# A change to a kernel

A Trainium2 kernel in raw Bass. Each change is traced through the code before it is run; then its result is given, and at the end why.

## The inputs

The reference program's inputs, by name, type and shape:

~~~text
x: float32 [2, 1024, 256]
ctx_1024: float32 [2, 77, 256]
fside_1x16xSxS2_0: float32 [1, 16, 1024, 77]
mask_BxS2_bk0: bool [2, 77]
g_xattn: float32 [4]
g_ffn: float32 [4]
L0_xattn_Wq: float32 [256, 256]
L0_xattn_bq: float32 [256]
L0_xattn_Wk: float32 [256, 256]
L0_xattn_bk: float32 [256]
L0_xattn_Wv: float32 [256, 256]
L0_xattn_bv: float32 [256]
L0_xattn_Wp: float32 [256, 256]
L0_xattn_bp: float32 [256]
L0_ffn_W_fc: float32 [1024, 256]
L0_ffn_b_fc: float32 [1024]
L0_ffn_A_fc: float32 [16, 256]
L0_ffn_B_fc: float32 [1024, 16]
L0_ffn_W_proj: float32 [256, 1024]
L0_ffn_b_proj: float32 [256]
L0_ffn_A_proj: float32 [16, 1024]
L0_ffn_B_proj: float32 [256, 16]
L1_xattn_W_a: float32 [256, 256]
L1_xattn_W_p: float32 [100, 256]
L1_xattn_V_p: float32 [1, 100]
L1_ffn_ln_g: float32 [256]
L1_ffn_ln_b: float32 [256]
L1_ffn_w_qkv_l: float32 [256, 1536]
L1_ffn_w_out_l: float32 [512, 256]
L1_ffn_null_q: float32 [256]
L1_ffn_rt_q: float32 [1, 256]
L1_ffn_rt_kv: float32 [1, 256]
L1_ffn_rms_g: float32 [256]
L1_ffn_w_q_h: float32 [256, 512]
L1_ffn_w_kv_h: float32 [256, 8, 128]
L1_ffn_null_kv: float32 [2, 8, 64]
L1_ffn_w_out_h: float32 [512, 256]
L2_xattn_w_sim: float32 [768]
L2_xattn_b_sim: float32 [1]
L2_xattn_W_qv: float32 [1024, 256]
L2_xattn_b_qv: float32 [256]
L2_ffn_wf: float32 [256, 256]
L2_ffn_uf: float32 [256, 256]
L2_ffn_bf: float32 [256]
L2_ffn_wi: float32 [256, 256]
L2_ffn_ui: float32 [256, 256]
L2_ffn_bi: float32 [256]
L2_ffn_wc: float32 [256, 256]
L2_ffn_uc: float32 [256, 256]
L2_ffn_bc: float32 [256]
L2_ffn_wo: float32 [256, 256]
L2_ffn_uo: float32 [256, 256]
L2_ffn_bo: float32 [256]
L2_ffn_in_c: float32 [256]
L3_xattn_q_w: float32 [256, 256]
L3_xattn_q_b: float32 [256]
L3_xattn_k_w: float32 [256, 256]
L3_xattn_k_b: float32 [256]
L3_xattn_v_w: float32 [256, 256]
L3_xattn_v_b: float32 [256]
L3_xattn_o_w: float32 [256, 256]
L3_xattn_o_b: float32 [256]
L3_ffn_gate_w: float32 [16, 256]
L3_ffn_w1: float32 [16, 256, 128]
L3_ffn_w3: float32 [16, 256, 128]
L3_ffn_w2: float32 [16, 128, 256]
~~~

## The kernel

This version passes the check below. Parts that the changes do not touch are left out, as marked.

~~~python
from contextlib import ExitStack
import numpy as np
import concourse.bass as bass
from concourse import mybir
F32 = mybir.dt.float32
BF16 = mybir.dt.bfloat16
U8 = mybir.dt.uint8
ALU = mybir.AluOpType
ACT = mybir.ActivationFunctionType
AX = mybir.AxisListType
P = 128
B, S, D = 2, 1024, 256
NT = B * S // P
HT = S // P
DC = D // P
SC = 77
H16, HD16 = 16, 16
HPC = P // HD16
HB32 = 32
HPG = P // HB32
SK = {"A": SC + 1, "G": SC}
# ... lines 22 to 33 left out
NEG = -1e30
MAGIC = 12582912.0
PACKS = {
    "const": [("ident", P), ("headmask", HPC), ("ones", P), ("before", P), ("slots", NKV)],
# ... lines 38 to 45 left out
    "G": [("wq", DC * D), ("wk", DC * D), ("wv", DC * D), ("wp", DC * D), ("bq", DC), ("bk", DC)],
    "H": [("gate", DC * NE)],
}
ROWS = {"A": [("bv", D), ("bp", D)], "B": [("bproj", D)], "D": [("rtq", D), ("rtkv", D), ("nullq", D), ("nv", HDH)],
        "E": [("bqv", D), ("bsim", 1)], "F": [("bo", D)], "G": [("bv", D), ("bp", D)]}
LOADS = {"A": 32, "B": 32 + 16 * 16, "C": 16, "D": 32, "E": 32, "F": 32, "G": 32, "H": 96}
# ... lines 52 to 57 left out
class Chain:
    def __init__(self, eng, sem):
        self.eng, self.sem, self.base, self.k, self.i, self.per = eng, sem, 0, 0, None, 0
    def link(self, ins):
        ins.then_inc(self.sem, 1)
        self.k += 1
        if self.i is None:
            self.eng.wait_ge(self.sem, self.base + self.k)
        else:
            self.eng.wait_ge(self.sem, self.i * self.per + (self.base + self.k))
    def follow(self, ins):
        ins.then_inc(self.sem, 1)
        self.k += 1
        self.eng.wait_ge(self.sem, self.base + self.k - 1)
    def loose(self, ins):
        ins.then_inc(self.sem, 1)
# ... lines 74 to 82 left out
def nth(i, per, k):
    return i * per + (k + 1)
TOTALS = {
    "xn_ready": {"A": 16, "B": 16, "C": 16, "D": 16, "E": 16, "F": 16, "G": 16, "H": 16},
    "xT_ps": {"A": 8, "B": 8, "C": 8, "D": 16, "E": 8, "F": 8, "G": 8, "H": 8},
    "xT_ready": {"A": 8, "B": 8, "C": 8, "D": 16, "E": 8, "F": 8, "G": 8, "H": 8},
    "x_new": {"A": 16, "B": 16, "C": 16, "D": 16, "E": 16, "F": 16, "G": 16, "H": 16},
    "y_ps": {"A": 16, "B": 16, "C": 16, "D": 16, "E": 16, "F": 8, "G": 16, "H": 16},
    "var": {"A": 1, "B": 1, "C": 1, "Dx": 1, "Dh": 1, "E": 1, "F": 1, "G": 1, "H": 1},
    "std": {"A": 1, "B": 1, "C": 1, "Dx": 1, "Dh": 1, "E": 1, "F": 1, "G": 1, "H": 1},
    "q_ps": {"A": 8, "G": 8},
    "q_ready": {"A": 8, "G": 8},
    "s_ps": {"A": 32, "C": 10, "D": 32, "E": 8, "G": 32},
    "p_ready": {"A": 32, "D": 32, "G": 32},
    "pT_ps": {"A": 32, "D": 32, "G": 32},
    "pT_ready": {"A": 32, "D": 32, "G": 32},
    "o_ps": {"A": 32, "D": 32, "G": 32},
    "on_ready": {"A": 32, "D": 32, "G": 32},
# ... lines 101 to 103 left out
    "kv_ps": {"A": 1, "G": 1},
    "kv_ready": {"A": 1, "G": 1},
    "sub_ready": {"A": 32, "G": 32},
}
def done(layer, name):
    total = 0
    for each, count in TOTALS[name].items():
        if each == layer:
            return total
        total += count
def build(nc, ins, out):
    ctx = ExitStack()
    with ctx:
        def sb(name, shape, dt=F32):
            return ctx.enter_context(nc.sbuf_tensor(name, shape, dt))
        sems = {}
        def sem(name):
            if name not in sems:
                sems[name] = ctx.enter_context(nc.semaphore(name))
            return sems[name]
        x = sb("x", [P, NT, D])
        hall = sb("hall", [P, NT, D])
        work = sb("work", [P, 9216])
        stats = sb("stats", [P, NT, 6])
        mean = sb("mean", [P, NT, 1])
        rstd = sb("rstd", [P, NT, 1])
        small = sb("small", [P, 512])
        gates = sb("gates", [P, 8])
        ctxT = sb("ctxT", [P, DC, B * SC])
# ... lines 133 to 139 stand in the diff
        for name in ("A", "B", "lora"):
            n = columns(PACKS[name])[1]
            place[name] = big[:, at_big:at_big + n]
            at_big += n
        for name in ("G", "H"):
# ... lines 145 to 152 stand in the diff
            packs[name] = place[name] if name in place else sb(f"pack_{name}", [P, n])
            pk[name] = {k: packs[name][:, a:b] for k, (a, b) in cols.items()}
        rows, rw = {}, {}
        for name, pack in ROWS.items():
            cols, n = columns(pack)
            rows[name] = sb(f"rows_{name}", [P, n])
# ... lines 159 to 177 left out
        hall_rows = nc.dram_tensor("hall_rows", (B * S, D), F32, kind="Internal").ap()
        NJ = B * S * TOP // P + NE
        expert_rows = nc.dram_tensor("expert_rows", (NJ * P, D), F32, kind="Internal").ap()
        score_rows = nc.dram_tensor("score_rows", (2 * B * HT, P), F32, kind="Internal").ap()
# ... lines 182 to 189 stand in the diff
        A = carve([("xn", (B, D)), ("xnT", (DC, B * P)), ("qT", (DC, B * P)), ("sub", (2, HPC * SC)),
                   ("p", (2, HPC * (SC + 1))), ("pT", (2, HPC * P)), ("oT", (B, DC * P)), ("tmp", (B, D)),
                   ("mx", (2, HPC)), ("den", (2, P)), ("em", (NU, HPC))])
        S_BANK = [0, 2]
        XT_BANK, Q_BANK, PT_BANK = 6, 5, 6
        O_REG, DEN_REG = ps[:, 4, 0:P], ps[:, 4, D:D + P]
        Y_REG = ps[:, 5, 0:D]
        def weights_of(L, u):
            return A["p"][:, u % 2, 0:HPC * SK[L]].rearrange("p (h s) -> p h s", h=HPC)
        def s_psum(u):
# ... lines 200 to 216 stand in the diff
            pe.wait_ge(sem("const_in"), 96)
            pe.wait_ge(sem(f"{L}_in"), LOADS[L])
            for c in range(DC):
                for ci in range(DC):
# ... lines 221 to 236 left out
            def queries(n):
                pe.wait_ge(s("xT_ready"), nth(n, 1, 0) + done(L, "xT_ready"))
                if n >= 2:
                    pe.wait_ge(s("x_new"), nth(n - 2, B, 0) + done(L, "x_new"))
# ... lines 241 to 246 left out
            def scores(i, u):
                b, c = UNITS[u]
                if u == 0:
                    pe.wait_ge(s("q_ready"), nth(i, 1, 0) + done(L, "q_ready"))
                if i or u >= 2:
                    pe.wait_ge(s("sub_ready"), nth(i, NU, u - 2) + done(L, "sub_ready"))
# ... lines 253 to 262 stand in the diff
                if u == 0:
                    pe.wait_ge(s("xT_ready"), min(i + 2, HT) + done(L, "xT_ready"))
                if i or u:
                    pe.wait_ge(s("pT_ready"), nth(i, NU, u - 1) + done(L, "pT_ready"))
                for h in range(HPC):
# ... lines 268 to 270 left out
            def weigh_v(i, u):
# ... lines 272 to 275 left out
                for half in (0, D):
                    for g in range(2):
                        for j in range(HPG):
                            h = 2 * j + g
                            lhsT = KV["count"][0:SK[L], b, g, :] if half else KV["vpad"][0:SK[L], b, c * HPC + h, :]
# ... lines 281 to 284 left out
            def project(i, b):
# ... lines 286 to 288 left out
                if i or b:
                    pe.wait_ge(s("x_new"), nth(i, B, b - 1) + done(L, "x_new"))
# ... lines 291 to 324 left out
        def heads16_act(act, L):
# ... lines 326 to 329 left out
            def exps(i, u):
# ... lines 331 to 334 left out
                sub = A["sub"][:, u % 2, :].rearrange("p (h s) -> p h s", h=HPC)
# ... lines 336 to 360 left out
        def finish(t, y, bias, gate, tmp, done):
            if bias is not None:
                chain_dve.link(nc.vector.tensor_tensor(tmp, y, bias, ALU.add))
                y = tmp
            chain_dve.link(nc.vector.scalar_tensor_tensor(out=x[:, t, :], in0=y, scalar=gates[:, gate:gate + 1], in1=x[:, t, :],
                                         op0=ALU.mult, op1=ALU.add))
            nc.vector.bn_stats(stats[:, t, :], x[:, t, :]).then_inc(done, 1)
        def heads16_dve(dve, L):
            link = chain_dve.link
# ... lines 370 to 372 left out
            dve.wait_ge(sem("const_in"), 96)
# ... lines 374 to 382 left out
            for c in range(DC):
                for b in range(B):
                    link(ve.scalar_tensor_tensor(
                        out=KV["kbd"][:, c, b, :].rearrange("p (h s) -> p h s", h=HPC),
                        in0=ps[:, c, b * SC:(b + 1) * SC].rearrange("p (o s) -> p o s", o=1).to_broadcast([P, HPC, SC]),
                        scalar=w["bk"][:, c:c + 1], in1=hm.rearrange("p (h o) -> p h o", o=1).to_broadcast([P, HPC, SC]),
                        op0=ALU.add, op1=ALU.mult))
# ... lines 390 to 399 stand in the diff
                link(ve.memset(KV["count"][0:SK[L], :, g, g * HD16:(g + 1) * HD16], 1.0))
            pairs = lambda v: v.rearrange("p (j g e) -> p j g e", g=2, e=HD16)
            for b in range(B):
                for g in range(2):
                    link(ve.tensor_tensor(KV["vpad"][0:SC, b].rearrange("p (j g) e -> p j g e", g=2)[:, :, g, g * HD16:(g + 1) * HD16],
# ... lines 405 to 411 stand in the diff
                dve.wait_ge(s("q_ps"), nth(n, 1, 0) + done(L, "q_ps"))
                for c in range(DC):
                    q = ve.tensor_scalar(A["qT"][:, c, :], ps[:, Q_BANK, c * D:(c + 1) * D], w["bq"][:, c:c + 1],
                                         HD16 ** -0.5, ALU.add, ALU.mult)
# ... lines 416 to 419 left out
            def shift(n, u):
                b, c = UNITS[u]
                m = A["mx"][:, u % 2, :]
                dve.wait_ge(s("s_ps"), nth(n, NU, u) + done(L, "s_ps"))
                if n or u >= 2:
                    dve.wait_ge(s("p_ready"), nth(n, NU, u - 2) + done(L, "p_ready"))
# ... lines 426 to 437 stand in the diff
                link(ve.tensor_reduce(m.rearrange("p (k h) -> p k h", k=2), src, AX.X, ALU.max))
                ve.tensor_tensor(quad(A["sub"][:, u % 2, :]), src,
                                 m.rearrange("p (k h o) -> p k h o", k=2, o=1).to_broadcast([P, 2, 4, SC]),
                                 ALU.subtract).then_inc(s("sub_ready"), 1)
            def normalise(n, u):
                b, c = UNITS[u]
# ... lines 444 to 454 stand in the diff
                finish(n + b * HT, Y_REG, rw[L]["bp"], {"A": 0, "G": 3}[L], A["tmp"][:, b, :], s("x_new"))
            take_q(0)
            normed(1)
            shift(0, 0)
# ... lines 459 to 483 left out
        def norm_dve(dve, L):
            link, ve = chain_dve.link, nc.vector
            m0, m1, v0, v1 = (stats[:, :, k] for k in (1, 4, 2, 5))
            half, t1 = small[:, 256:256 + NT], small[:, 272:272 + NT]
# ... lines 488 to 495 left out
            link(ve.reciprocal(rstd[:, :, 0], rstd[:, :, 0]))
# ... lines 497 to 502 left out
        def ffn_max_dve(dve):
            dve.wait_ge(sem("B_in"), LOADS["B"])
            for k, name in enumerate(("fc", "proj")):
                nc.vector.tensor_reduce(small[:, 300 + k:301 + k], pk["B"][name], AX.X, ALU.max,
                                        apply_absolute_value=True).then_inc(sem("B_absmax"), 1)
        def ffn_setup_pool(pool):
# ... lines 509 to 511 left out
            for k in range(2):
                mxa, scale = (small[:, c + k:c + k + 1] for c in (304, 302))
                pool.wait_ge(sem("B_absmax"), k + 1)
                chain.link(gp.partition_all_reduce(mxa, small[:, 300 + k:301 + k], P, bass.bass_isa.ReduceOp.max))
                gp.tensor_scalar(scale, mxa, 1.0 / 127.0, 0.0, ALU.mult, ALU.add).then_inc(sem("B_scale"), 1)
                pool.wait_ge(sem("B_scale"), k + 1)
            for k, name in enumerate(("fc", "proj")):
                w, q = pk["B"][name], quant
                scale, inv = (small[:, c + k:c + k + 1] for c in (302, 306))
                pool.wait_ge(sem("B_inv"), k + 1)
                chain.link(gp.tensor_scalar(q, w, inv, MAGIC, ALU.mult, ALU.add))
                chain.link(gp.tensor_scalar(q, q, -MAGIC, 1.0, ALU.add, ALU.mult))
                chain.link(gp.tensor_scalar(q, q, 127.0, -128.0, ALU.min, ALU.max))
                chain.link(gp.tensor_scalar(q, q, scale, 0.0, ALU.mult, ALU.add))
                chain.link(gp.tensor_tensor(q, q, w, ALU.subtract))
# ... lines 527 to 532 stand in the diff
        def ffn_setup_dve(dve):
            dve.wait_ge(sem("B_quantised"), 2)
            for k, name in enumerate(("fc", "proj")):
                w = pk["B"][name]
                src = ps[:, 4 * k:4 * k + 4, :].rearrange("p k n -> p (k n)")
# ... lines 538 to 540 left out
        def ffn_pe(pe):
            w, lo = pk["B"], pk["lora"]
            pe.wait_ge(sem("B_in"), LOADS["B"])
            pe.wait_ge(sem("x_new"), NT + done("A", "x_new"))
# ... lines 545 to 561 left out
            def pair(n, more, first=False):
# ... lines 563 to 574 left out
                for b in range(B):
                    pe.wait_ge(sem("x_new"), nth(n, B, b) - B + done("B", "x_new"))
# ... lines 577 to 584 left out
            with pe.Fori(1, HT - 1) as i:
                pair(i, True)
            pair(HT - 1, False)
        def ffn_act(act):
# ... lines 589 to 595 left out
                                         bias=pk["B"]["bfc"][:, f:f + 1]).then_inc(sem("B_h_ready"), 1)
# ... lines 597 to 599 left out
            with act.Fori(0, HT - 1) as i:
                pair(i, True)
            pair(HT - 1, False)
        def ffn_dve(dve):
# ... lines 604 to 608 left out
            def pair(n, more):
# ... lines 610 to 612 left out
                for b in range(B):
                    dve.wait_ge(sem("y_ps"), nth(n, B, b) + done("B", "y_ps"))
                    finish(n + b * HT, ps[:, 5 + b, 0:D], rw["B"]["bproj"], 4, BW["tmp"][:, b, :], sem("x_new"))
            normed(0)
            ffn_setup_dve(dve)
            with dve.Fori(0, HT - 1) as i:
                chain_dve.begin(i, 4)
                pair(i, True)
            chain_dve.end(HT - 1)
# ... lines 622 to 624 left out
        CW = carve([("xn", (2, B, D)), ("xnT", (2, DC, B * P)), ("hidT", (B * P,)), ("keys", (DC, B * SC)), ("score", (CG, B, CN, SC)),
                    ("step", (CT, SC + 1)), ("count", (CT, SC)), ("e", (CG, CT, SC)), ("dist", (CG, CT, SC)), ("aT", (2, 4 * P)),
                    ("ez", (CG, B, CN)), ("pos", (5, CT)), ("edge", (SC + 1,))])
        CW["waT"] = CW["aT"].rearrange("p a b -> p (a b)")[:, 0:DC * D].rearrange("p (c n) -> p c n", c=DC)
        def local_pe(pe):
# ... lines 630 to 674 left out
            def weigh(g, r):
                pe.wait_ge(sem("aT_ready"), 2 * g + r + 1 + done("C", "aT_ready"))
                if g:
                    pe.wait_ge(sem("x_new"), 4 * (r + 1) + done("C", "x_new"))
# ... lines 679 to 735 left out
        def local_dve(dve):
            link, ve = chain_dve.link, nc.vector
            pos = CW["pos"]
            iota = pk["C"]["iota"].rearrange("p (o s) -> p o s", o=1).to_broadcast([P, CT, SC])
            edge = CW["edge"].rearrange("p (o s) -> p o s", o=1).to_broadcast([P, CT, SC + 1])
            over_s = lambda v, n=SC: v.rearrange("p (t o) -> p t o", o=1).to_broadcast([P, CT, n])
# ... lines 742 to 751 left out
            def counts(g):
# ... lines 753 to 755 left out
                link(ve.reciprocal(pos[:, 0, :], pos[:, 0, :]))
# ... lines 757 to 765 left out
                link(ve.tensor_tensor(CW["count"], CW["step"][:, :, 1:SC + 1], CW["step"][:, :, 0:SC], ALU.subtract))
            def shifted(g):
                e = CW["e"][:, g]
                link(ve.tensor_scalar(e, CW["count"], 0.0, NEG, ALU.is_equal, ALU.mult))
                link(ve.tensor_tensor(e, e, CW["score"][:, g].rearrange("p b n s -> p (b n) s"), ALU.add))
                link(ve.tensor_reduce(pos[:, 4, :], e, AX.X, ALU.max))
                ve.tensor_tensor(e, e, over_s(pos[:, 4, :]), ALU.subtract).then_inc(sem("C_sc_ready"), 1)
            def weights(g):
                e, a = CW["e"][:, g], CW["dist"][:, g]
                dve.wait_ge(sem("C_e_ready"), g + 1)
                link(ve.tensor_tensor(e, e, CW["count"], ALU.mult))
                link(ve.tensor_reduce(pos[:, 4, :], e, AX.X, ALU.add))
                link(ve.reciprocal(pos[:, 4, :], pos[:, 4, :]))
# ... lines 779 to 781 left out
            def update(g, r):
                for k in range(4):
# ... lines 784 to 786 left out
                    finish(t, ps[:, ((5, 7), (0, 1))[r][k // B], k % B * D:(k % B + 1) * D], None, 1, None, sem("x_new"))
            normed(0)
            normed(1)
            link(ve.memset(CW["edge"][:, 0:1], NEG))
            link(ve.tensor_scalar(CW["edge"][:, 1:SC], pk["C"]["iota"][:, 0:SC - 1], 3.0, None, ALU.add))
            link(ve.memset(CW["edge"][:, SC:SC + 1], -NEG))
# ... lines 793 to 813 left out
        ET = hflat.rearrange("p (n c b t) -> p n c b t", n=HT, c=DC, b=B)
        EHALF = HT // 2
        HC_BANK, HC_COL_BANK = 6, 7
        def sim_pe(pe):
# ... lines 818 to 820 left out
            for c in range(DC):
                mm = nc.tensor.matmul(ps[:, 7, 0:B * SC], w["w2"][:, c:c + 1].to_broadcast([P, P]), ctxT[:, c, :],
# ... lines 823 to 855 left out
            def from_weighed(i, b):
                y = ps[:, 4 + i % 2 * 2 + b, 0:D]
                if i >= 2:
                    pe.wait_ge(sem("x_new"), nth(i - 2, B, b) + done("E", "x_new"))
# ... lines 860 to 872 left out
            def batch_mean():
                pe.wait_ge(sem("E_step"), 4)
                for b in range(B):
                    for r in range(2):
                        for j in range(4):
                            t = r * 4 + j
                            mm = nc.tensor.matmul(ps[j * HB32:(j + 1) * HB32, HC_BANK, b * D:(b + 1) * D],
                                                  EW["wr"][:, b, t:t + 1].to_broadcast([P, HB32]), x[:, b * HT + t, :],
# ... lines 881 to 914 left out
        def heavy_pool(pool):
            pool.wait_ge(sem("rows_out"), 32)
            for b in range(B):
                pool.wait_ge(sem("D_slots"), 3 * b + 2)
                for m in range(NSLOT // P):
                    nc.gpsimd.indirect_dma_start(out=GATHERED[b][:, m, :], out_offset=None, in_=hall_rows[:, :],
                                                 in_offset=bass.IndirectOffsetOnAxis(ap=slot_idx[:, b, m:m + 1], axis=0)
                                                 ).then_inc(sem("D_rows"), 16)
        def sim_pool(pool):
            pool.wait_ge(sem("E_step"), 2)
            nc.gpsimd.partition_all_reduce(EW["m"][:, 1, :], EW["m"][:, 0, :], P,
                                           bass.bass_isa.ReduceOp.max).then_inc(sem("E_mall_ready"), 1)
        def sim_act(act):
# ... lines 928 to 931 left out
            for n in range(HT):
                act.wait_ge(sem("xT_ps"), nth(n, 1, 0) + done("E", "xT_ps"))
                nc.scalar.copy(hflat[:, n * 4 * P:(n + 1) * 4 * P], ps[:, n % 2, :]).then_inc(sem("xT_ready"), 1)
# ... lines 935 to 944 left out
        def sim_dve(dve):
            link, ve = chain_dve.link, nc.vector
# ... lines 947 to 953 left out
            per_tile = lambda v: v.rearrange("p n (b o) -> p n b o", o=1).to_broadcast([P, EHALF, B, SC])
# ... lines 955 to 964 left out
            def largest(h):
                dve.wait_ge(sem("s_ps"), (h + 1) * EHALF + done("E", "s_ps"))
                ve.tensor_tensor(half(EW["sim"], h).rearrange("p (k j) b s -> p k j (b s)", k=2),
                                 ps[:, 2 + 2 * h:4 + 2 * h, 0:2 * B * SC].rearrange("p k (j s) -> p k j s", j=2),
                                 EW["srow"].rearrange("p (k j s) -> p k j s", k=1, j=1).to_broadcast([P, 2, 2, B * SC]),
                                 ALU.add).then_inc(sem("E_taken"), 1)
                dve.wait_ge(sem("E_taken"), h + 1)
                link(ve.tensor_reduce(half(EW["mx"], h), half(EW["sim"], h), AX.X, ALU.max))
# ... lines 973 to 975 left out
            def weights(h):
                dve.wait_ge(sem("E_exp"), h + 1)
                link(ve.tensor_reduce(half(EW["sum"], h), half(EW["sim"], h), AX.X, ALU.add))
                link(ve.reciprocal(half(EW["sum"], h), half(EW["sum"], h)))
                ve.tensor_tensor(half(EW["sim"], h), half(EW["sim"], h), per_tile(half(EW["sum"], h)),
                                 ALU.mult).then_inc(sem("E_soft"), 1)
            def products(i):
                dve.wait_ge(sem("E_hq_ready"), nth(i, 1, 0))
                ve.tensor_tensor(EW["ehT"][:, i % 2, :], hflat[:, i * 4 * P:(i + 1) * 4 * P], EW["hqT"][:, i % 2, :],
                                 ALU.mult).then_inc(sem("E_eh_ready"), 1)
            def update(i):
                for b in range(B):
                    dve.wait_ge(sem("y_ps"), nth(i, B, b) + done("E", "y_ps"))
                    finish(i + b * HT, ps[:, 4 + i % 2 * 2 + b, 0:D], rw["E"]["bqv"], 2, EW["tmp"][:, b, :], sem("x_new"))
# ... lines 990 to 993 left out
            link(ve.tensor_reduce(EW["pick"], ident.rearrange("p (g e) -> p g e", e=HB32)[:, :, 0], AX.X, ALU.add))
# ... lines 995 to 1003 left out
            ve.tensor_reduce(EW["m"][:, 0, :], EW["mx"].rearrange("p n b -> p b n"), AX.X, ALU.max).then_inc(sem("E_step"), 1)
            below_largest(1)
            dve.wait_ge(sem("E_mall_ready"), 1)
            ve.tensor_tensor(EW["wgt"], EW["mx"].rearrange("p n b -> p b n"),
                             EW["m"][:, 1, :].rearrange("p (b o) -> p b o", o=1).to_broadcast([P, B, HT]),
# ... lines 1009 to 1013 left out
            ve.tensor_reduce(EW["c4"][:, 1, :], EW["wrm"], AX.X, ALU.add).then_inc(sem("E_step"), 1)
# ... lines 1015 to 1042 left out
        def rnn_pe(pe):
            w = pk["F"]
            pe.wait_ge(sem("F_in"), LOADS["F"])
            pe.wait_ge(sem("x_new"), NT + done("E", "x_new"))
# ... lines 1047 to 1148 left out
        def rnn_dve(dve):
# ... lines 1150 to 1189 left out
            def update(s):
                for j in range(FJ):
                    dve.wait_ge(sem("F_h_ready"), s * FJ + j + 1)
                    for b in range(B):
                        finish(s * FJ + j + b * HT, GW["y"][:, j, b, :], None, 6, None, sem("x_new"))
# ... lines 1195 to 1246 left out
        def light_dve(dve):
# ... lines 1248 to 1254 left out
                                     ALU.subtract, ALU.mult).then_inc(sem("D_h_ready"), 1)
                for j in range(2):
                    t = i * 2 + j
                    dve.wait_ge(sem("D_h_ready"), nth(i, 2, j))
# ... lines 1259 to 1350 left out
            def take_v(b):
                for j in range(NV):
                    dve.wait_ge(sem("D_v_ps"), nth(b, NV, j))
                    ve.tensor_copy(LB["v"][:, j, :], ps[:, V_BANK[j], :]).then_inc(sem("D_v_ready"), 1)
                    if j == 3:
# ... lines 1356 to 1359 left out
                        ve.memset(heads(WINDOW, 0), NEG).then_inc(sem("D_blocked"), 1)
            def row_max(n, u):
                dve.wait_ge(sem("s_ps"), nth(n, 2, u) + done("D", "s_ps"))
                ve.tensor_reduce(LW["nm"][:, u, :], ps[:, 1 + 2 * u:3 + 2 * u, :].rearrange("p k (h s) -> p (k h) s", h=2),
                                 AX.X, ALU.max, negate=True).then_inc(sem("D_nm_ready"), 1)
            def weigh_sum(n, u):
                dve.wait_ge(sem("p_ready"), nth(n, 2, u) + done("D", "p_ready"))
                ve.reciprocal(LW["rs"][:, u, :], LW["sum"][:, u, :]).then_inc(sem("D_rs"), 1)
# ... lines 1368 to 1622 left out
        def route_dve(dve):
# ... lines 1624 to 1636 left out
            ve.tensor_reduce(RT["gm"], RT["tie"], AX.X, ALU.max).then_inc(sem("D_gm"), 1)
# ... lines 1638 to 1654 left out
        def route_pool(pool):
# ... lines 1656 to 1662 left out
            gp.partition_all_reduce(RT["gstar"], RT["gm"], P, bass.bass_isa.ReduceOp.max).then_inc(sem("D_gstar"), 1)
# ... lines 1664 to 1673 left out
        def route_sp(sp):
            sp.wait_ge(sem("D_sc"), 1)
            sp.dma_start(score_rows, LW["eT"][0:NR, 0:P]).then_inc(sem("rows_out"), 16)
            sp.wait_ge(sem("rows_out"), 16)
            sp.wait_ge(sem("D_v_ps"), NV * B)
# ... lines 1679 to 1681 left out
            sp.wait_ge(sem("D_scaled"), NT)
            sp.dma_start(hall_rows.rearrange("(t p) d -> p t d", p=P), hall[:, :, :]).then_inc(sem("rows_out"), 16)
# ... lines 1684 to 1686 left out
        def heavy_dve(dve):
# ... lines 1688 to 1738 left out
            def weigh_sum(b, u):
# ... lines 1740 to 1746 left out
                ve.tensor_tensor(two(HWK["A"][:, u % 2, :]), two(r["nv"][:, c * P:(c + 1) * P]),
                                 pn.rearrange("p (j o) -> p j o", o=1).to_broadcast([P, 2, DH]), ALU.mult).then_inc(sem("D_soft"), 1)
# ... lines 1749 to 1753 left out
            def scatter(b):
                for t in range(HT):
# ... lines 1756 to 1759 left out
                    ve.bn_stats(stats[:, n, :], x[:, n, :]).then_inc(sem("x_new"), 1)
# ... lines 1761 to 1833 left out
        def heavy_pe(pe):
# ... lines 1835 to 1915 left out
            def weigh_v(b, u):
# ... lines 1917 to 1923 left out
                for j in range(2):
                    nc.tensor.matmul(ps[j * DH:(j + 1) * DH, bank, P:2 * P], HWK["rs"][:, u % 2, j:j + 1].to_broadcast([P, DH]), ident,
# ... lines 1926 to 1933 left out
                nc.tensor.matmul(ps[:, bank, 0:P], HWK["A"][:, u % 2, :], ident, start=False, stop=True,
                                 skip_group_check=True).then_inc(sem("D_oh_ps"), 1)
# ... lines 1936 to 1941 left out
            def scatter(b):
                pe.wait_ge(sem("D_routed"), (b + 1) * QC)
                for t in range(HT):
                    if t >= 4:
                        pe.wait_ge(sem("x_new"), b * HT + t - 3 + done("D", "x_new"))
# ... lines 1947 to 1952 left out
            for b in range(B):
                if b:
                    scatter(b - 1)
                    pe.wait_ge(sem("x_new"), b * HT + done("D", "x_new"))
# ... lines 1957 to 1994 left out
        tile_idx = sb("tile_idx", [P, NJ], mybir.dt.uint32)
        back_idx = sb("back_idx", [P, NT, TOP], mybir.dt.uint32)
        expert_at = sb("expert_at", [1, NJ], mybir.dt.int32)
# ... lines 1998 to 2001 left out
        per_t = lambda v: v.rearrange("p (t o) -> p t o", o=1).to_broadcast([P, NT, NE])
        per_e = lambda v: v.rearrange("p (o e) -> p o e", o=1).to_broadcast([P, NT, NE])
        def moe_pe(pe):
# ... lines 2005 to 2048 left out
            def gate_up(j, at):
# ... lines 2050 to 2052 left out
                for c in range(DC):
                    mm = nc.tensor.matmul(ps[:, GU_B[j % 2], 0:2 * INTER], MW["xT"][:, j % 2, c * P:(c + 1) * P],
                                          big[:, bass.ds(at + c * 2 * INTER, 2 * INTER)], start=c == 0, stop=c == DC - 1)
# ... lines 2056 to 2061 left out
            def down(j, at):
# ... lines 2063 to 2065 left out
                nc.tensor.matmul(ps[:, YT_B[j % 2], 0:D], MW["actT"][:, j % 2, :], big[:, bass.ds(at + EW2, D)],
# ... lines 2067 to 2069 left out
            def expert(j):
                m = j // NREG
                if j % NREG == 0:
                    pe.load(regs[m % 2], expert_at[0:1, m * NREG:(m + 1) * NREG])
# ... lines 2074 to 2110 left out
        def moe_dve(dve):
            link, loose, ve = chain_dve.link, chain_dve.loose, nc.vector
# ... lines 2113 to 2125 left out
            link(ve.tensor_reduce(MW["pcol"], pk["const"]["before"], AX.X, ALU.add))
# ... lines 2127 to 2130 left out
            link(ve.tensor_reduce(c16[:, 0, :], raw, AX.X, ALU.max))
            ve.tensor_tensor(pr, raw, per_t(c16[:, 0, :]), ALU.subtract).then_inc(sem("H_step"), 1)
            dve.wait_ge(sem("H_exp"), 1)
            link(ve.tensor_reduce(c16[:, 0, :], pr, AX.X, ALU.add))
            link(ve.reciprocal(c16[:, 0, :], c16[:, 0, :]))
# ... lines 2136 to 2138 left out
            chain_dve.settle()
# ... lines 2140 to 2142 left out
            link(ve.tensor_reduce(c16[:, 2, :], gt, AX.X, ALU.add))
# ... lines 2144 to 2155 left out
            link(ve.tensor_tensor(eq, ps[:, COUNT_B, 0:NE].rearrange("p (e o) -> p e o", o=1).to_broadcast(sq),
                                  MW["thr"].rearrange("p (o e) -> p o e", o=1).to_broadcast(sq), ALU.is_gt))
            link(ve.tensor_reduce(MW["ce"], eq, AX.X, ALU.add))
# ... lines 2159 to 2165 left out
            chain_dve.settle()
# ... lines 2167 to 2171 left out
            for t in range(NT):
# ... lines 2173 to 2178 left out
                ve.tensor_tensor(HOT_HI[:, t % 2], slots[:, 0:NJ].rearrange("p (o j) -> p o j", o=1).to_broadcast(wide),
                                 hi[:, t, :].rearrange("p (k o) -> p k o", o=1).to_broadcast(wide), ALU.is_equal).then_inc(sem("H_hot"), 1)
            chain_dve.settle()
# ... lines 2182 to 2185 left out
            link(ve.tensor_tensor(ejc, slots[0:1, 0:NJ].rearrange("p (j o) -> p j o", o=1).to_broadcast(jt),
                                  MW["end"][0:1, :].rearrange("p (o e) -> p o e", o=1).to_broadcast(jt), ALU.is_ge))
            link(ve.tensor_reduce(EJ_AT[0:1, 0:NJ], ejc, AX.X, ALU.add))
# ... lines 2189 to 2204 left out
            def weights(m):
                if m == 0:
                    link(ve.tensor_scalar(back_idx[:, :, :], u4, -1.0, None, ALU.add))
                elif m == 1:
                    link(ve.tensor_reduce(c16[:, 3, :], MW["top"][:, :, 0:TOP], AX.X, ALU.add))
                elif m == 2:
                    link(ve.reciprocal(c16[:, 3, :], c16[:, 3, :]))
# ... lines 2212 to 2215 left out
                elif m < 5 + 3 * TOP:
# ... lines 2217 to 2222 left out
                    else:
                        link(ve.tensor_reduce(MW["gate"][:, k, :], eq, AX.X, ALU.add))
# ... lines 2225 to 2235 left out
            for t in range(NT):
# ... lines 2237 to 2242 left out
                add.then_inc(sem("x_new"), 1)
        def moe_pool(pool):
# ... lines 2245 to 2247 left out
            for j in range(NJ):
                if j >= HT:
                    pool.wait_ge(sem("H_gT_ps"), j - HT + 1)
                gp.indirect_dma_start(out=FETCH_BUF[:, j % HT, :], out_offset=None, in_=hall_rows[:, :],
                                      in_offset=bass.IndirectOffsetOnAxis(ap=tile_idx[:, j:j + 1], axis=0)
# ... lines 2253 to 2257 left out
            for t in range(NT):
                if t >= NGB:
                    pool.wait_ge(sem("x_new"), t - NGB + 1 + done("H", "x_new"))
                for k in range(TOP):
                    gp.indirect_dma_start(out=hall[:, t % NGB * TOP + k, :], out_offset=None, in_=expert_rows[:, :],
                                          in_offset=bass.IndirectOffsetOnAxis(ap=back_idx[:, t, k:k + 1], axis=0)
                                          ).then_inc(sem(f"H_fetch{t % NGB}"), 16)
        def moe_sp(sp):
            out_v = out.rearrange("b (t p) d -> p (b t) d", p=P)
            sp.wait_ge(sem("xn_ready"), NT + done("H", "xn_ready"))
            sp.dma_start(hall_rows.rearrange("(t p) d -> p t d", p=P), hall[:, :, :]).then_inc(sem("rows_out"), 16)
            for i in range(NJ // 2):
                sp.wait_ge(sem("H_y"), 2 * i + 2)
                sp.dma_start(expert_rows[2 * i * P:2 * (i + 1) * P].rearrange("(j p) d -> p j d", p=P),
                             MW["y"][:, i % 3]).then_inc(sem(f"H_out{i % 3}"), 16)
            for i in range(NT // 2):
                sp.wait_ge(sem("x_new"), 2 * i + 2 + done("H", "x_new"))
                sp.dma_start(out_v[:, 2 * i:2 * i + 2, :], x[:, 2 * i:2 * i + 2, :]).then_inc(sem("out_done"), 16)
            sp.wait_ge(sem("out_done"), 16 * (NT // 2))
        chain_dve = None
        @block.sync
        def _(sp):
            x_tiles = "b (t p) d -> p (b t) d"
            sp.dma_start(x[:, :, :], ins["x"].rearrange(x_tiles, p=P)).then_inc(sem("x_in"), 16)
            sp.dma_start(packs["const"][:, :], ins["const"]).then_inc(sem("const_in"), 16)
            sp.dma_start(gates[:, :], ins["gates"].partition_broadcast(P)).then_inc(sem("const_in"), 16)
# ... lines 2284 to 2290 stand in the diff
                    sp.dma_start(rows[name][:, :], ins["rows_" + name].partition_broadcast(P)).then_inc(sem(f"{name}_in"), 16)
            def load_bands():
                src, at = ins["pack_lora"], 0
                for name, whole, step in (("afc", D, lambda j: j // 2), ("bfcT", F0, lambda j: j % 2),
                                          ("aproj", F0, lambda j: j), ("bprojT", D, lambda j: 0)):
                    n = pk["lora"][name].shape[1]
                    for j in range(4):
                        sp.dma_start(pk["lora"][name][j * HB32:j * HB32 + RANK, :],
                                     src[:, at + step(j) * n:at + (step(j) + 1) * n]).then_inc(sem("B_in"), 16)
                    at += whole
            for name in ("A", "B", "C", "D", "E", "F"):
# ... lines 2302 to 2307 stand in the diff
            load("H")
            for k in range(2):
                for c in range(DC):
# ... lines 2311 to 2321 stand in the diff
            moe_pool(pool)
        @block.scalar
        def _(act):
            act.wait_ge(sem("const_in"), 96)
# ... lines 2326 to 2340 left out
            norm_act(act, "G")
            heads16_act(act, "G")
# ... lines 2343 to 2345 left out
        def _(pe):
# ... lines 2347 to 2354 left out
            pe.wait_ge(sem("x_new"), NT + done("F", "x_new"))
            heads16_pe(pe, "G")
            moe_pe(pe)
        @block.vector
        def _(dve):
            nonlocal chain_dve
            chain_dve = Chain(dve, sem("dve_chain"))
            dve.wait_ge(sem("x_in"), 16)
            with dve.Fori(0, NT // 4) as i:
# ... lines 2364 to 2369 left out
            dve.wait_ge(sem("x_new"), NT + done("A", "x_new"))
            norm_dve(dve, "B")
            ffn_dve(dve)
            dve.wait_ge(sem("x_new"), NT + done("B", "x_new"))
            norm_dve(dve, "C")
# ... lines 2375 to 2380 stand in the diff
            heavy_dve(dve)
            dve.wait_ge(sem("x_new"), NT + done("D", "x_new"))
            sim_dve(dve)
            dve.wait_ge(sem("x_new"), NT + done("E", "x_new"))
            rnn_dve(dve)
            dve.wait_ge(sem("x_new"), NT + done("F", "x_new"))
            norm_dve(dve, "G")
            heads16_dve(dve, "G")
            dve.wait_ge(sem("x_new"), NT + done("G", "x_new"))
# ... lines 2390 to 2394 left out
def kernel(**inputs):
# ... lines 2396 to 2400 left out
    packs = {
        "const": [np.eye(P, dtype=np.float32), np.kron(np.eye(HPC), np.ones((HD16, 1))).astype(np.float32),
# ... lines 2403 to 2443 left out
    arrays |= {
        "x": v["x"], "gates": np.concatenate([v["g_xattn"], v["g_ffn"]]), "ctx": ctx,
        "ctxT": ctx.transpose(2, 0, 1).reshape(DC, P, B * SC).transpose(1, 0, 2),
        "mask": v["mask_BxS2_bk0"], "maskT": v["mask_BxS2_bk0"].T,
        "fside": v["fside_1x16xSxS2_0"],
        "maskR": np.where(masked, NEG, 0.0).astype(ml_dtypes.bfloat16),
# ... lines 2450 to 2455 left out
    ins = {k[3:]: nc.dram_tensor(k, a.shape, mybir.dt.from_np(a.dtype), kind="ExternalInput").ap()
           for k, a in arrays.items()}
    out = nc.dram_tensor("out", (B, S, D), F32, kind="ExternalOutput").ap()
    build(nc, ins, out)
    return run_bass_kernel_spmd(nc, [arrays], core_ids=[0]).results[0]["out"]
~~~

## The check

Each version is built for the chip and then run in the instruction-level simulator with its race detector on. The run must end, and the outputs must be finite and agree with the reference within bounds. A version can fail by a data race, a semaphore race, a deadlock, NaN or inf, wrong values, a read of memory that it has not written, or a refusal by the build. The simulator fills memory that was never written with NaN and refuses most reads of bytes that still belong to an earlier tile.

## Change 1, to the kernel above

~~~diff
--- before.py
+++ after.py
@@ -133,7 +133,8 @@
         ctxN = sb("ctxN", [SC, B, D])
         route = sb("route", [P, 640])
         mask8 = sb("mask8", [SC, B], U8)
-        maskrow8 = sb("maskrow8", [1, B, SC], U8)
+        maskall8 = sb("maskall8", [P, B * SC], U8)
+        mask_add = sb("mask_add", [P, B, SC])
         big = sb("big", [P, 12288])
         dpack = sb("dpack", [P, columns(PACKS["D"])[1]])
         place, at_big, at_d = {"D": dpack}, 0, 0
@@ -145,8 +146,8 @@
             n = columns(PACKS[name])[1]
             place[name] = dpack[:, at_d:at_d + n]
             at_d += n
-        bias_sb = dpack[:, at_d:at_d + 2 * H16 * SC].rearrange("p (j n) -> p j n", j=2)
-        at_d += 2 * H16 * SC
+        bias_sb = dpack[:, at_d:at_d + 2 * B * H16 * SC].rearrange("p (j n) -> p j n", j=2)
+        at_d += 2 * B * H16 * SC
         packs, pk = {}, {}
         for name, pack in PACKS.items():
             cols, n = columns(pack)
@@ -182,8 +183,7 @@
         hflat = hall[:, :, :].rearrange("p t d -> p (t d)")
         KV = carve([("kbd", (DC, B, HPC * SC)), ("vpad", (B, H16, HB32)), ("count", (B, 2, HB32))], hflat)
         keep = small[0:SC, 0:B]
-        maskrow = sb("maskrow", [1, B, 4, SC], BF16)
-        onesb = sb("onesb", [1, P], BF16)
+        masked_bias = nc.dram_tensor("masked_bias", (HT, P, B * H16 * SC), F32, kind="Internal").ap()
         block = ctx.enter_context(nc.Block())
         UNITS = [(b, c) for b in range(B) for c in range(DC)]
         NU = len(UNITS)
@@ -200,17 +200,34 @@
             return ps[:, S_BANK[u % 2]:S_BANK[u % 2] + 2, 0:4 * SC].rearrange("p k (h s) -> p k h s", h=4)
         def quad(ap):
             return ap.rearrange("p (k h s) -> p k h s", k=2, h=4)
+        BIAS_IN = hflat[:, 0:H16 * SC]
+        BIAS_OUT = hflat[:, H16 * SC:(1 + B) * H16 * SC]
+        def mask_bias_sp(sp):
+            def fetch(n):
+                sp.dma_start(BIAS_IN.rearrange("p (h s) -> p h s", h=H16),
+                             ins["fside"][:, :, n * P:(n + 1) * P, :].rearrange("o h p s -> p (o h) s")).then_inc(sem("G_bias_in0"), 16)
+            sp.wait_ge(sem("x_new"), NT + done("A", "x_new"))
+            fetch(0)
+            for n in range(HT):
+                sp.wait_ge(sem("G_bias_free"), n + 1)
+                sp.dma_start(masked_bias[n], BIAS_OUT).then_inc(sem("G_bias_out"), 16)
+                if n + 1 < HT:
+                    fetch(n + 1)
+        def mask_bias_pool(pool):
+            for n in range(HT):
+                pool.wait_ge(sem("G_bias_in0"), 16 * (n + 1))
+                if n:
+                    pool.wait_ge(sem("G_bias_out"), 16 * n)
+                for b in range(B):
+                    add = nc.gpsimd.tensor_tensor(BIAS_OUT[:, b * H16 * SC:(b + 1) * H16 * SC].rearrange("p (h s) -> p h s", h=H16),
+                                                  BIAS_IN.rearrange("p (h s) -> p h s", h=H16),
+                                                  mask_add[:, b:b + 1, :].to_broadcast([P, H16, SC]), ALU.add)
+                add.then_inc(sem("G_bias_free"), 1)
         def load_bias(sp):
-            def load(n, j):
-                sp.dma_start(bias_sb[:, j, :].rearrange("p (h s) -> p h s", h=H16),
-                             ins["fside"][:, :, bass.ds(n * P, P), :].rearrange("o h p s -> p (o h) s")
-                             ).then_inc(sem(f"G_bias_in{j}"), 16)
-            load(0, 0)
-            load(1, 1)
-            with sp.Fori(1, HT // 2) as i:
-                for j in range(2):
-                    sp.wait_ge(sem("G_bias_free"), i * 2 + (j - 1))
-                    load(i * 2 + j, j)
+            for n in range(HT):
+                if n >= 2:
+                    sp.wait_ge(sem("G_bias_free"), HT + n - 1)
+                sp.dma_start(bias_sb[:, n % 2, :], masked_bias[n]).then_inc(sem(f"G_bias_in{n % 2}"), 16)
         def heads16_pe(pe, L):
             w = pk[L]
             s = lambda n: sem(n if n in TOTALS else f"{L}_{n}")
@@ -253,10 +270,7 @@
                 for k in range(2):
                     o = ps[:, S_BANK[u % 2] + k, 0:4 * SC]
                     mm = nc.tensor.matmul(o, A["qT"][:, c, b * P:(b + 1) * P],
-                                          KV["kbd"][:, c, b, k * 4 * SC:(k + 1) * 4 * SC], start=True, stop=L == "A")
-                    if L == "G":
-                        mm = nc.tensor.matmul(o, onesb[:, :], maskrow[:, b, :, :].rearrange("p r s -> p (r s)"),
-                                              start=False, stop=True)
+                                          KV["kbd"][:, c, b, k * 4 * SC:(k + 1) * 4 * SC], start=True, stop=True)
                 mm.then_inc(s("s_ps"), 1)
             def turn_p(i, u):
                 pe.wait_ge(s("p_ready"), nth(i, NU, u) + done(L, "p_ready"))
@@ -390,10 +404,10 @@
             if L == "G":
                 link(ve.tensor_copy(keep, mask8[:, :]))
                 link(ve.tensor_scalar(keep, keep, -1.0, 1.0, ALU.mult, ALU.add))
-                link(ve.tensor_copy(small[0:1, 8:8 + B * SC], maskrow8[:, :, :].rearrange("p b s -> p (b s)")))
-                link(ve.tensor_scalar(maskrow[:, :, :, :], small[0:1, 8:8 + B * SC].rearrange("p (b o s) -> p b o s", b=B, o=1)
-                                      .to_broadcast([1, B, 4, SC]), NEG, None, ALU.mult))
-                link(ve.memset(onesb[:, :], 1.0))
+                all_masked, counted = small[:, 4:4 + B], small[:, 8:8 + B]
+                link(ve.tensor_reduce(all_masked, mask_add[:, :, :], AX.X, ALU.max))
+                link(ve.tensor_scalar(all_masked, all_masked, 0.0, None, ALU.is_lt))
+                link(ve.tensor_tensor(counted[0:SC], keep, all_masked[0:SC], ALU.max))
             link(ve.memset(KV["vpad"][0:SK[L]], 0.0))
             link(ve.memset(KV["count"][0:SK[L]], 0.0))
             for g in range(2):
@@ -405,7 +419,7 @@
                                           pairs(ps[0:SC, 2 + b, 0:D])[:, :, g], pairs(rw[L]["bv"][0:SC, :])[:, :, g], ALU.add))
                 if L == "G":
                     link(ve.tensor_scalar(KV["vpad"][0:SC, b], KV["vpad"][0:SC, b], keep[:, b:b + 1], None, ALU.mult))
-                    link(ve.tensor_scalar(KV["count"][0:SC, b], KV["count"][0:SC, b], keep[:, b:b + 1], None, ALU.mult))
+                    link(ve.tensor_scalar(KV["count"][0:SC, b], KV["count"][0:SC, b], counted[0:SC, b:b + 1], None, ALU.mult))
             link(ve.memset(small[:, 511:512], 0.0))
             dve.sem_inc(s("kv_ready"), 1)
             def take_q(n):
@@ -426,12 +440,12 @@
                 src = s_psum(u)
                 if L == "G":
                     if u == 0:
-                        dve.wait_ge(sem(f"G_bias_in{n % 2}"), nth(n // 2, 1, 0) * 16)
+                        dve.wait_ge(sem(f"G_bias_in{n % 2}"), 16 * (n // 2 + 1 + (HT if n % 2 == 0 else 0)))
                     ins_ = ve.tensor_tensor(quad(A["sub"][:, u % 2, :]), src,
-                                            quad(bias_sb[:, n % 2, c * HPC * SC:(c + 1) * HPC * SC]), ALU.add)
+                                            quad(bias_sb[:, n % 2, (b * H16 + c * HPC) * SC:(b * H16 + (c + 1) * HPC) * SC]), ALU.add)
                     if u == NU - 1:
                         ins_.then_inc(s("bias_free"), 1)
-                        dve.wait_ge(s("bias_free"), nth(n, 1, 0))
+                        dve.wait_ge(s("bias_free"), HT + n + 1)
                     else:
                         link(ins_)
                     src = quad(A["sub"][:, u % 2, :])
@@ -444,11 +458,7 @@
                 dst = A["oT"][:, b, c * P:(c + 1) * P]
                 den = A["den"][:, u % 2, :]
                 dve.wait_ge(s("o_ps"), nth(n, NU, u) + done(L, "o_ps"))
-                if L == "A":
-                    link(ve.reciprocal(den, DEN_REG))
-                else:
-                    link(ve.tensor_scalar(den, DEN_REG, 1e-6, None, ALU.max))
-                    link(ve.reciprocal(den, den))
+                link(ve.reciprocal(den, DEN_REG))
                 ve.tensor_tensor(dst, O_REG, den, ALU.mult).then_inc(s("on_ready"), 1)
             def update(n, b):
                 dve.wait_ge(s("y_ps"), nth(n, B, b) + done(L, "y_ps"))
@@ -527,6 +537,9 @@
                 gp.tensor_tensor(w, w, q, ALU.add).then_inc(sem("B_quantised"), 1)
                 pool.wait_ge(sem("B_quantised"), k + 1)
         def ffn_inv_dve(dve):
+            flat_mask = mask_add[:, :, :].rearrange("p b s -> p (b s)")
+            chain_dve.link(nc.vector.tensor_copy(flat_mask, maskall8[:, :]))
+            chain_dve.link(nc.vector.tensor_scalar(flat_mask, flat_mask, NEG, None, ALU.mult))
             for k in range(2):
                 dve.wait_ge(sem("B_scale"), k + 1)
                 nc.vector.reciprocal(small[:, 306 + k:307 + k], small[:, 302 + k:303 + k]).then_inc(sem("B_inv"), 1)
@@ -2284,7 +2297,7 @@
             sp.dma_start(ctxT[:, :, :], ins["ctxT"]).then_inc(sem("const_in"), 16)
             sp.dma_start(ctxN[:, :, :], ins["ctx"].rearrange("b s d -> s b d")).then_inc(sem("const_in"), 16)
             sp.dma_start(mask8[:, :], ins["maskT"]).then_inc(sem("const_in"), 16)
-            sp.dma_start(maskrow8[:, :, :], ins["mask"].rearrange("(o b) s -> o b s", o=1)).then_inc(sem("const_in"), 16)
+            sp.dma_start(maskall8[:, :], ins["mask"].rearrange("b s -> (b s)").partition_broadcast(P)).then_inc(sem("const_in"), 16)
             def load(name):
                 sp.dma_start(packs[name][:, :], ins["pack_" + name]).then_inc(sem(f"{name}_in"), 16)
                 if name in ROWS:
@@ -2302,6 +2315,7 @@
                 load(name)
                 if name == "B":
                     load_bands()
+            mask_bias_sp(sp)
             route_sp(sp)
             sp.wait_ge(sem("x_new"), NT + done("D", "x_new"))
             load("G")
@@ -2311,11 +2325,13 @@
                     sp.dma_start(MB[:, :, (2 * c + k) * INTER:(2 * c + k + 1) * INTER],
                                  ins[("w1", "w3")[k]][:, :, c, :]).then_inc(sem("H_in"), 16)
             sp.dma_start(MB[:, :, EW2:], ins["w2"]).then_inc(sem("H_in"), 16)
+            sp.wait_ge(sem("G_bias_out"), 16 * HT)
             load_bias(sp)
             moe_sp(sp)
         @block.gpsimd
         def _(pool):
             ffn_setup_pool(pool)
+            mask_bias_pool(pool)
             route_pool(pool)
             heavy_pool(pool)
             sim_pool(pool)
@@ -2375,6 +2391,7 @@
             local_dve(dve)
             dve.wait_ge(sem("x_new"), NT + done("C", "x_new"))
             norm_dve(dve, "Dx")
+            dve.wait_ge(sem("G_bias_out"), 16 * HT)
             light_dve(dve)
             dve.wait_ge(sem("D_x_light"), NT)
             route_dve(dve)
~~~

### Trace

1. Hunks in order.
   - `maskrow8` becomes `maskall8 [P, B*SC]` U8, and `mask_add [P, B, SC]` F32 is new.
   - `bias_sb` in `dpack` doubles to two slots of 2464 columns.
   - `maskrow` and `onesb` go; DRAM `masked_bias (8, 128, 2464)` comes.
   - `BIAS_IN`/`BIAS_OUT` lie in `hflat`. `mask_bias_sp` and `mask_bias_pool` use `G_bias_in0`, `G_bias_free`, `G_bias_out`. `load_bias` is rewritten.
   - `scores` loses the second matmul.
   - The G set-up gains `all_masked` at `small[:, 4:6]` and `counted` at `small[:, 8:10]`; `count` is scaled by `counted`.
   - `shift` has new thresholds and a `b` offset. `normalise` drops the 1e-6 clamp.
   - `ffn_inv_dve` fills `mask_add`. One const DMA changes. Calls are added on SP and Pool, and waits for `G_bias_out` on SP and DVE.

2. Sizes and shapes. `hflat` has 16·256 = 4096 columns. `BIAS_IN` is 0:1232 and `BIAS_OUT` is 1232:3696, so both fit without overlap. `masked_bias[n]` is [128, 2464], equal to `BIAS_OUT` and to one `bias_sb` slot. Separate SBUF tensors lose 1232 + 256 bytes per partition and gain 616. Inside `dpack` the G pack takes 4·512 + 4 = 2052 columns, H takes 2·NE, and the bias takes 4928. The width of `PACKS["D"]` is in left-out lines, so whether about 7000 columns fit cannot be settled here; no printed line shows an overrun.

3. Mask load. `ins["mask"].rearrange("b s -> (b s)").partition_broadcast(P)` gives [128, 154], matching `maskall8`. The const DMAs are const, gates, ctxT, ctxN, mask8 and maskall8: six times 16 is 96, the value waited for.

4. Who writes `mask_add` before Pool reads it? `ffn_inv_dve` links the copy and the multiply, and only then performs the reciprocals that increment `B_inv`. Pool runs `pool.wait_ge(sem("B_inv"), k + 1)` in `ffn_setup_pool`, before `mask_bias_pool`. Both writes have completed by then. The copy reads `maskall8`, which needs `const_in` on DVE. `heads16_dve` waits for 96; the call site of `ffn_inv_dve` lies in left-out lines. If it follows `heads16_dve(dve, "A")` the read is ordered; the printed lines do not decide it.

5. Does `fetch(0)` overwrite live bytes of `hflat`? Layer A keeps `KV` there: 2464 + 1024 + 128 = 3616 columns. SP waits `x_new` at 16, which needs every `finish` of A, each behind `y_ps`, behind `on_ready` and `o_ps`. The last score and value matmuls are complete, so the KV reads are over. The printed carve of layer C names no second argument, unlike KV. The location of `quant` and of layer B's carve is not printed. With 3616 of 4096 columns taken by KV, a 2048-column `quant` used beside layer A could not live in `hflat`, but whether it is used beside A is unprinted too.

6. Trips of the mask pipeline, SP against Pool.
   - n=0: fetch gives `in0` 16. Pool waits 16, makes two adds, and `free` becomes 1. SP waits 1, sends `BIAS_OUT`, and fetches tile 1.
   - n=1: Pool waits `in0` 32 and `out` 16, so the first store has finished reading `BIAS_OUT` before it is rewritten. `free` becomes 2.
   - n=4: waits are `in0` 80 and `out` 64; `free` becomes 5.
   - n=7: waits are 128 and 112; `free` becomes 8; no further fetch follows.
   Each fetch waits until the adds reading `BIAS_IN` completed, and only one DMA per semaphore is in flight. The increment sits on the second add only. Both adds are on Pool; the Trainium skill's PSUM page states GpSimdE queues are strict FIFO. Its GPSIMD page warns that cores are not held at an instruction boundary, yet each core finishes its share of the first before starting the second, and completion joins all eight. The adds write disjoint columns and neither reads the other's output. This closes.

7. Pool operands. `BIAS_OUT`, `BIAS_IN` and the broadcast `mask_add[:, b:b + 1, :]` are all F32 SBUF, shape [128, 16, 77]. No PSUM operand occurs. Legal.

8. Reuse of `hflat` in layer D. DVE waits `G_bias_out` 128 before `light_dve`, whose write increments `D_h_ready`. The final store has read its bytes by then. The store of `hall` to `hall_rows` waits `D_scaled`, later still. Any ACT or PE access to `hall` ahead of `light_dve` would be in left-out lines.

9. Can the new waits close a cycle? SP blocks after all loads A to F are issued. Pool needs `B_absmax` and `B_inv` from DVE, neither of which needs the pipeline. DVE then waits for `G_bias_out` only after layer C. SP reaches `route_sp` afterwards, and `D_sc` is produced after that. No cycle.

10. Second use of the semaphores. `load_bias` starts with `in0` = 128, `free` = 8.
    - n=0 raises `in0` to 144; `shift` waits 16·(0+1+8) = 144.
    - n=1 raises `in1` to 16; the wait is 16.
    - n=2: SP waits `free` 8+1 = 9, DVE's increment after tile 0. `in0` goes to 160, the wait is 16·10.
    - n=5: SP waits 12, tile 3 done; `in1` reaches 48, the wait is 16·3.
    - n=6: SP waits 13, tile 4 done; `in0` reaches 192, the wait is 16·12.
    - n=7: SP waits 14, tile 5 done; `in1` reaches 64.
    DVE waits its own increment at 8+n+1. Pool's eight increments are ordered before DVE's through `G_bias_out`, so no wait can be met by the wrong producer.

11. DRAM read after write: SP waits `sem("G_bias_out"), 16 * HT` before `load_bias`, so all eight stores landed. The skill's DMA page asks for exactly that completion wait. The writes to `dpack` stay behind `x_new` of D, and earlier tenants of the widened columns, if any besides D, are unprinted.

12. Index in `shift`: `(b*16 + c*8)*77` to `(b*16 + (c+1)*8)*77` is 616 columns. Largest, b=1, c=1: 1848 to 2464, inside the slot and in the order Pool wrote it. The semaphore name uses `{n % 2}`, as the removed line also did, so n is a Python integer.

13. Values. Masked columns get fside − 1e30, which is −1e30 in fp32. With one unmasked column, masked ones exponentiate to 0 and the count sum is at least 1, from the maximum. With all masked, differences are 0 and exponentials 1. `keep` zeroes `vpad`; does the denominator become 0 without the clamp? `all_masked` is 1 as the maximum is below 0, so `counted` is 1 and the sum is 77; 0/77 = 0, which the clamp also gave. Unmasked entries are −0.0, for which `is_lt` 0 is false. For an ordinary batch `counted` equals `keep`.

14. `counted[0:SC]` and `keep` both start at partition 0, with two columns each. The set-up instructions are linked. `small[:, 4:8]` is newly used; other tenants at that time are not printed. The single score matmul per bank has `start=True, stop=True`, and `s_ps` is still incremented once per unit.

15. Weighing. No fault follows from the printed lines. The riskiest access is the DMA and Pool use of `hflat` between A and D, closed by `x_new` at 16 in front and `dve.wait_ge(sem("G_bias_out"), 16 * HT)` behind. The remaining risk is in unseen lines: `dpack` width, the place of `quant`, the call site of `ffn_inv_dve`. The forecast is a pass.

Verdict before the run: it passes the check (chance of passing: 79 in 100).

### Result

The version passed the check. It also gave the right result on a Trainium2 chip.

## Why change 1 passed

A near version failed with a data race:

~~~text
RaceCondition: Single-core race (core 0)
WRITE(hall) without proper synchronization with prior op READ(hall) which is Pool instruction #40, but this WRITE is only synchronized with Pool instructions through #24.
Prior Instruction I-313 :  PL TensorTensor out=[dt.float32@hall_set+2464:[[4096, 128], [1, 1232]]] in=[dt.float32@hall_set:[[4096, 128], [1, 1232]], dt.float32@mask_add_set+77:[[154, 128], [0, 16], [1, 77]]] op=AluOpType.add  update:S[G_bias_free]++1
[cut]
~~~

From that version to this one:

~~~diff
--- before.py
+++ after.py
@@ -2392,4 +2392,5 @@
             dve.wait_ge(sem("x_new"), NT + done("C", "x_new"))
             norm_dve(dve, "Dx")
+            dve.wait_ge(sem("G_bias_out"), 16 * HT)
             light_dve(dve)
             dve.wait_ge(sem("D_x_light"), NT)
~~~

The weakest place is the borrowed use of `hall` between layers A and D. `BIAS_IN` is columns 0:1232 and `BIAS_OUT` 1232:3696 of `hflat`, read and written by Pool and by SP's DMAs on a timeline of their own while DVE works through B and C. Layer D then writes `hall` again.

The near version lacked only `dve.wait_ge(sem("G_bias_out"), 16 * HT)` before `light_dve(dve)`. Its message names a write to `hall` ordered only through Pool instruction #24, against Pool read #40. The prior operation I-313 is the b=1 add: output at column 2464, input at column 0, so the bytes at stake are `BIAS_IN`. The later writer is not named; a DVE write in `light_dve` is likely.

The added wait closes a chain. A count of 128 needs all eight stores. The last store follows `sp.wait_ge(sem("G_bias_free"), n + 1)` at 8, which the last Pool add supplies. That add waited for the last fetch. So every fetch, add and store is complete before DVE enters `light_dve`. The rule comes from the message and the code: reuse of a buffer by another engine must wait for its earlier readers. The Trainium skill's DMA page adds that only the full completion count shows a DMA has finished.

The trace in hindsight. The forecast was right. Step 8 decided it, with step 6 giving the order inside the pipeline. Step 14 is false where it says "`small[:, 4:8]` is newly used": `all_masked` is `small[:, 4:4 + B]`, columns 4:6, and `counted` is 8:10.

The thresholds 144, 160 and 192 for `G_bias_in0` recount correctly.

Steps 2, 4, 5, 8 and 14 left doubts on unprinted lines: the width of `dpack`, the call site of `ffn_inv_dve`, the place of `quant`, early accesses to `hall`, and other tenants of `small`. The build and the simulator raised none of them, and the chip gave the right result; the unprinted lines themselves stay unseen.

To carry over. When a side pipeline on Pool and DMA queues borrows a buffer between two layers, check that the next layer's first writer waits for the pipeline's final completion count, as well as that the pipeline waits for the previous owner.
